# AdaLN transformer block: reworked activation quantizer, last-batch norm and down-projection tail, start-up transposes and schedule constants

A Trainium2 kernel in Tile, reviewed for correctness before it was run.

## The reference

~~~python
import numpy as np
import jax
import jax.numpy as jnp
def _softmax(x, axis=-1):
    return jax.nn.softmax(x, axis=axis)
def _gelu(x):
    return jax.nn.gelu(x, approximate=True)
def _silu(x):
    return jax.nn.silu(x)
def _sigmoid(x):
    return jax.nn.sigmoid(x)
def _layernorm(x, axis=-1, eps=1e-05):
    m = jnp.mean(x, axis=axis, keepdims=True)
    v = jnp.var(x, axis=axis, keepdims=True)
    return (x - m) / jnp.sqrt(v + eps)
def _scatter_add(tgt, idx, src, axis=0):
    return tgt.at[idx].add(src)
def _segment_sum(src, seg, n):
    return jax.ops.segment_sum(src, seg, n)
kernel_name = 'mk_adaln_d1_jaxref_r4_218331'
def setup_inputs(seed: int=0):
    np.random.seed(seed)
    _w = jnp.asarray
    def _L0_attn_setup():
        import jax, jax.numpy as jnp
        import numpy as np
        KEY_DIM = 16
        key = jax.random.key(seed)
        k1, k2, k3, k4, k5 = jax.random.split(key, 5)
        B, N, D, H, KD, VD = (2, 512, 256, 16, 16, 64)
        return {'x': jax.random.normal(k1, (B, N, D), dtype=jnp.float32), 'query_proj': jax.random.normal(k2, (H, KD, D), dtype=jnp.float32) * 0.02, 'key_proj': jax.random.normal(k3, (H, KD, D), dtype=jnp.float32) * 0.02, 'value_proj': jax.random.normal(k4, (H, VD, D), dtype=jnp.float32) * 0.02, 'output_proj': jax.random.normal(k5, (D, H, VD), dtype=jnp.float32) * 0.02}
    _L0_attn_in = _L0_attn_setup()
    def _L0_ffn_setup():
        import jax, jax.numpy as jnp
        import numpy as np
        BLOCK = 16
        _GRID = jnp.array([0.0, 0.5, 1.0, 1.5, 2.0, 3.0, 4.0, 6.0], dtype=jnp.float32)
        _MID = jnp.array([0.25, 0.75, 1.25, 1.75, 2.5, 3.5, 5.0], dtype=jnp.float32)
        def fp4_quant_dequant(x):
            shape = x.shape
            xb = x.reshape(shape[:-1] + (shape[-1] // BLOCK, BLOCK))
            scale = jnp.max(jnp.abs(xb), axis=-1, keepdims=True) / 6.0
            scale = jnp.maximum(scale, jnp.float32(1e-12))
            xn = xb / scale
            idx = jnp.searchsorted(_MID, jnp.abs(xn))
            q = _GRID[idx] * jnp.sign(xn) * scale
            return q.reshape(shape)
        def fp4_linear(x, w):
            xq = fp4_quant_dequant(x)
            wq = fp4_quant_dequant(w)
            return jnp.einsum('bsk,nk->bsn', xq, wq)
        key = jax.random.key(seed)
        k1, k2, k3, k4 = jax.random.split(key, 4)
        H, I = (256, 704)
        x = jax.random.normal(k1, (4, 1024, H), dtype=jnp.float32)
        w_gate = jax.random.normal(k2, (I, H), dtype=jnp.float32) * 0.02
        w_up = jax.random.normal(k3, (I, H), dtype=jnp.float32) * 0.02
        w_down = jax.random.normal(k4, (H, I), dtype=jnp.float32) * 0.02
        return {'x': x, 'w_gate': w_gate, 'w_up': w_up, 'w_down': w_down}
    _L0_ffn_in = _L0_ffn_setup()
    _L0_c = _w((lambda *s: np.random.randn(*s).astype(np.float32) * 0.05)(2, 256))
    _L0_wmod = _w((lambda *s: np.random.randn(*s).astype(np.float32) * 0.05)(256, 6 * 256) * 256 ** (-0.5))
    _d = {'L0_attn_x': _L0_attn_in['x'], 'L0_attn_query_proj': _L0_attn_in['query_proj'], 'L0_attn_key_proj': _L0_attn_in['key_proj'], 'L0_attn_value_proj': _L0_attn_in['value_proj'], 'L0_attn_output_proj': _L0_attn_in['output_proj'], 'L0_ffn_w_gate': _L0_ffn_in['w_gate'], 'L0_ffn_w_up': _L0_ffn_in['w_up'], 'L0_ffn_w_down': _L0_ffn_in['w_down'], 'L0_c': _L0_c, 'L0_wmod': _L0_wmod}
    _x0 = _d['L0_attn_x']
    _d['L0_attn_x'] = jax.random.normal(jax.random.fold_in(jax.random.key(seed), 1), (2, 2048, 256), dtype=_x0.dtype)
    del _x0
    return _d
def reference(L0_attn_x, L0_attn_query_proj, L0_attn_key_proj, L0_attn_value_proj, L0_attn_output_proj, L0_ffn_w_gate, L0_ffn_w_up, L0_ffn_w_down, L0_c, L0_wmod):
    def _L0_attn_ref(x, query_proj, key_proj, value_proj, output_proj):
        import jax, jax.numpy as jnp
        import numpy as np
        KEY_DIM = 16
        q = jnp.einsum('bnd,hkd->bnhk', x, query_proj)
        k = jnp.einsum('bnd,hkd->bnhk', x, key_proj)
        v = jnp.einsum('bnd,hvd->bnhv', x, value_proj)
        sim = jnp.einsum('bnkh,bmhk->bnhm', q, k)
        scale = jnp.asarray(1.0 / np.sqrt(KEY_DIM), dtype=sim.dtype)
        attn = jax.nn.softmax(sim * scale, axis=1)
        o = jnp.einsum('bnhm,bmhv->bnhv', attn, v)
        return jnp.einsum('bnhv,dhv->bnd', o, output_proj)
    def _L0_ffn_ref(x, w_gate, w_up, w_down):
        import jax, jax.numpy as jnp
        import numpy as np
        BLOCK = 16
        _GRID = jnp.array([0.0, 0.5, 1.0, 1.5, 2.0, 3.0, 4.0, 6.0], dtype=jnp.float32)
        _MID = jnp.array([0.25, 0.75, 1.25, 1.75, 2.5, 3.5, 5.0], dtype=jnp.float32)
        def fp4_quant_dequant(x):
            shape = x.shape
            xb = x.reshape(shape[:-1] + (shape[-1] // BLOCK, BLOCK))
            scale = jnp.max(jnp.abs(xb), axis=-1, keepdims=True) / 6.0
            scale = jnp.maximum(scale, jnp.float32(1e-12))
            xn = xb / scale
            idx = jnp.searchsorted(_MID, jnp.abs(xn))
            q = _GRID[idx] * jnp.sign(xn) * scale
            return q.reshape(shape)
        def fp4_linear(x, w):
            xq = fp4_quant_dequant(x)
            wq = fp4_quant_dequant(w)
            return jnp.einsum('bsk,nk->bsn', xq, wq)
        gate = fp4_linear(x, w_gate)
        y = fp4_linear(x, w_up)
        h = jax.nn.silu(gate) * y
        return fp4_linear(h, w_down)
    x = L0_attn_x
    mod = (_silu(L0_c) @ L0_wmod).reshape(L0_c.shape[0], 6, 1, -1)
    sa, ca, ga, sb, cb, gb = (mod[:, 0], mod[:, 1], mod[:, 2], mod[:, 3], mod[:, 4], mod[:, 5])
    ga = (2 * (ga >= 0) - 1) * jnp.maximum(jnp.abs(ga), 0.25)
    gb = (2 * (gb >= 0) - 1) * jnp.maximum(jnp.abs(gb), 0.25)
    h = _layernorm(x, axis=-1) * (1 + ca) + sa
    x = x + ga * _L0_attn_ref(h, L0_attn_query_proj, L0_attn_key_proj, L0_attn_value_proj, L0_attn_output_proj)
    h = _layernorm(x, axis=-1) * (1 + cb) + sb
    x = x + gb * _L0_ffn_ref(h, L0_ffn_w_gate, L0_ffn_w_up, L0_ffn_w_down)
    return x
_drawn_inputs = setup_inputs
def setup_inputs(seed=0):
    import zlib
    import numpy as np
    out = dict(_drawn_inputs(seed))
    spreads = {}
    factors = {'L0_attn_query_proj': 8.0,
     'L0_attn_key_proj': 8.0,
     'L0_attn_value_proj': 8.0,
     'L0_attn_output_proj': 8.0,
     'L0_ffn_w_gate': 7.731,
     'L0_ffn_w_up': 7.375,
     'L0_ffn_w_down': 7.314,
     'L0_c': 7.198,
     'L0_wmod': 7.369}
    for name, (base, spread) in spreads.items():
        noise = np.random.default_rng([zlib.crc32(name.encode()), seed]).standard_normal(out[name].shape)
        drawn = base * np.exp(spread * noise) if base else spread * noise
        out[name] = jnp.asarray(drawn.astype(out[name].dtype))
    for name, factor in factors.items():
        out[name] = (out[name] * factor).astype(out[name].dtype)
    return out
~~~

## The kernel before

This version passed the check below.

Parts that the change does not touch are left out, as marked.

~~~python
import heapq
from contextlib import ExitStack
from itertools import count
import concourse.bass as bass
import concourse.tile as tile
from concourse import mybir
from concourse.masks import make_identity
from concourse._compat import with_exitstack
F32 = mybir.dt.float32
F32R = mybir.dt.float32r
I32 = mybir.dt.int32
U32 = mybir.dt.uint32
AF = mybir.ActivationFunctionType
ALU = mybir.AluOpType
AX = mybir.AxisListType
PSUM = bass.MemoryType.PSUM
DRAM = bass.MemoryType.DRAM
P = 128
EPS = 1e-5
MISC = 1
AHEAD = 5
PPE = 0.12
CHANGE = 0.1
PDVE = 0.04
PACT = 0.05
LAG = 4.0
HALF = 0.22
WPACE = 0.5
NPACE = 0.2
FPACE = 0.4
FFN = 9
MODS_DUE = 3, 4.0
WEIGHTS_DUE = 6, 210
COPY_MARGIN = 0.5
QUANTIZE_MARGIN = 2
WEIGHTS_MARGIN = 3
TAIL_MARGIN = 1
PROJECT_DUE = -0.5, 1.2, 2, 2
NORM_DUE = -0.4, -0.2, 0.6
STATS_LEAD = 4
NORM_LEAD = 2.5
LAST_LEAD = 0.5
SPLIT = 1
MODS = ("ga", "sb", "cb", "gb")
class Op:
    def __init__(self, engine, cost, emit, delay=0.0, table=None, mode=None, port=False):
        self.engine, self.cost, self.emit = engine, cost, emit
        self.delay, self.table, self.mode = delay, table, mode
        self.port = port
class Either:
    def __init__(self, *ops):
        self.ops = ops
class Best(Either):
    def __init__(self, *ops, margin=0.0):
        self.ops, self.margin = ops, margin
class Free:
    def __init__(self, op):
        self.op = op
class Wait:
    def __init__(self, after=(), take=(), early=0.0):
        self.after, self.take, self.early = after, take, early
class Chain:
    def __init__(self, gen, due, pace):
        self.gen, self.due, self.pace = gen, due, pace
        self.base = 0.0
        self.end = 0.0
        self.engine = None
        self.what = None
class Order:
    SAME = {"PE": 0.0, "DVE": 0.16, "ACT": 0.13, "POOL": 0.12, "SP": 0.0}
    CROSS = 0.2
    TABLE = 1.3
    DRAIN = {"rows": 0.108, "columns": 0.098, "full": 0.1, None: 0.0}
    LOAD = {"rows": 0.107, "columns": 0.046, "full": 0.104}
    def __init__(self, rooms, ahead, patience):
# ... lines 76 to 82 left out
        self.mode = None
    def add(self, gen, due, pace=0.0):
        heapq.heappush(self.later, (due, next(self.seq), gen, pace))
    def signal(self, key, of=1, early=0.0):
        n, t = self.counts.get(key, (0, 0.0))
        n, t = n + 1, max(t, self.chain.end - early)
# ... lines 89 to 92 left out
    def give(self, name, n=1, place=0):
        for _ in range(n):
            heapq.heappush(self.rooms[name], (self.chain.end, place))
    def due(self, due):
        self.chain.due = due
    def advance(self, c, value=None):
# ... lines 99 to 193 left out
class Queue:
    def __init__(self, name, engine):
        self.name, self.engine = name, engine
    def __getattr__(self, method):
        f = getattr(self.engine, method)
        def make(*args, **kw):
            op = Op(self.name, *self.estimate(method, args, kw, lambda: f(*args, **kw)))
            op.port = self.name == "POOL" or self.name == "DVE" and self.shares(method, args, kw)
            return op
        return make
    @staticmethod
    def shares(method, args, kw):
        aps = [a for a in args if isinstance(a, bass.AP) and size(a) > 1]
        if any(a.space == PSUM for a in aps) or "accum_out" in kw:
            return False
        return len(aps) > 2 or method in ("tensor_scalar", "tensor_copy")
    def estimate(self, method, args, kw, emit):
# ... lines 211 to 215 left out
        if self.name == "PE":
# ... lines 217 to 224 left out
            if out.shape[0] <= 64:
                first = out.start_partition() == 0
                return (stream + 0.005 if first else 0.005), emit, 0.0, None, "columns"
            return stream + 0.005, emit, 0.0, None, "full"
        sb = all(a.space != PSUM for a in aps)
        if self.name == "ACT":
            t = 0.05 + n / 1200 + 0.04 * sb
            func = kw.get("func", args[2] if method == "activation" else None)
            table = {AF.Exp: "exp", AF.Silu: "silu"}.get(func)
            t += 0.093 * sum(isinstance(kw.get(k), bass.AP) for k in ("bias", "scale"))
            t += 0.17 * isinstance(kw.get("accum_out"), bass.AP)
            return t, emit, 0.0, table
        if self.name == "POOL":
            if method == "tensor_scalar":
                return 0.16 + 0.083 * len(aps[2:]) + n * 0.001, emit
            if n == 1:
                return 0.28, emit
            spread = any(len(a.ap) > 2 and a.ap[-1][0] == 0 for a in aps)
            return 0.08 + n * (0.0019 if spread else 0.0023), emit
        if method == "reciprocal":
            return 0.07 + n * 0.0063, emit
        scalars = method == "tensor_scalar" and len(aps) > 2
        fast = method in ("tensor_scalar", "tensor_copy") and sb and not scalars
        if fast:
            return 0.065 + n * 0.00052, emit
        if "accum_out" in kw:
            return 0.065 + 0.07 * scalars + n * 0.00104, emit, 0.05
        return 0.03 + 0.035 * (not sb) + 0.06 * (scalars and not sb) + n * 0.00104, emit
@with_exitstack
def adaln_block(
    ctx: ExitStack,
    tc: tile.TileContext,
    x_in: bass.AP,
    wq: bass.AP,
# ... lines 259 to 267 left out
):
    nc = tc.nc
    B, N, D = x_in.shape
    KD = 16
    H = wq.shape[1] // KD
    VD = wv.shape[1] // H
    I = w_gate.shape[0]
    KC = D // P
    NT = N // P
    NCH = N // 512
    NG = NT // 4
    HB = P // KD
    NB = H // HB
    NQUAD = H // 4
    QV = 4 * VD
    IH = I // 2
    IC = 6
    ROWS = -(-IH // 3)
    CHUNK = [IH - 2 * (IH // 3) if c % 3 == 2 else IH // 3 for c in range(IC)]
    CHUNK_AT = [sum(CHUNK[:c]) for c in range(IC)]
    BLK = 16
    SCALE = 1.0 / KD ** 0.5
    PER = H * NT
    T, V, A, G, S = (
# ... lines 292 to 307 left out
    )
    signal, give, due = order.signal, order.give, order.due
    const = ctx.enter_context(tc.tile_pool(name="const", bufs=1))
    xp = ctx.enter_context(tc.tile_pool(name="xp", bufs=6))
    dram = ctx.enter_context(tc.tile_pool(name="dram", bufs=1, space=DRAM))
    ps_o = ctx.enter_context(tc.tile_pool(name="ps_o", bufs=2, space=PSUM))
    ps_s = ctx.enter_context(tc.tile_pool(name="ps_s", bufs=1, space=PSUM))
    hp = ctx.enter_context(tc.tile_pool(name="hp", bufs=1))
    headp = ctx.enter_context(tc.tile_pool(name="headp", bufs=2))
    spool = ctx.enter_context(tc.tile_pool(name="spool", bufs=4))
    op_ = ctx.enter_context(tc.tile_pool(name="op", bufs=3))
    vp = ctx.enter_context(tc.tile_pool(name="vp", bufs=5))
    w2 = ctx.enter_context(tc.tile_pool(name="w2", bufs=2))
    small = ctx.enter_context(tc.tile_pool(name="small", bufs=6))
    def banks(place, name):
        return ps_s.tile([P, 2, 512], F32, tag=f"s{place}", name=name)
    def leave(place):
        give("s", place=place)
        give("misc")
    OTHER = ["s", "misc"]
    def either(first, second, margin):
        return Best(first, second, margin=COPY_MARGIN if margin is None else margin)
    def copy(dst, src, margin=None):
        return either(A.copy(dst, src), V.tensor_copy(dst, src), margin)
    def matmuls(dst, pairs):
        return [
            T.matmul(dst, lhsT=l, rhs=r, start=(k == 0), stop=(k == len(pairs) - 1))
            for k, (l, r) in enumerate(pairs)
        ]
    def twin(dst, pairs):
        return [
            T.matmul(
                dst[c : c + 64],
                lhsT=l[:, c : c + 64],
                rhs=r,
                start=(k == 0),
                stop=(k == len(pairs) - 1),
            )
            for k, (l, r) in enumerate(pairs)
            for c in (0, 64)
        ]
    xs = {}
    def x_src(b, g):
        return x_in[b, g * 512 : (g + 1) * 512, :].rearrange("(t p) d -> p t d", p=P)
    def x_tile(b, t):
        return xs[b, t // 4][:, t % 4, :]
    ca1_t = const.tile([P, KC, B], F32, tag="ca1_t", name="ca1_t")
    sa_t = const.tile([P, KC, B], F32, tag="sa_t", name="sa_t")
    mods = const.tile([P, B, 4, D], F32, tag="mods", name="mods")
    def mod(b, which):
        return mods[:, b, MODS.index(which), :]
    wqk_sb = const.tile([P, 2, KC, H * KD], F32, tag="wqk", name="wqk_sb")
    wg_t = const.tile([P, KC, I], F32, tag="wg_t", name="wg_t")
    wu_t = const.tile([P, KC, I], F32, tag="wu_t", name="wu_t")
    wd_t = const.tile([P, IC, D], F32, tag="wd_t", name="wd_t")
    cs = const.tile([P, KC, B], F32, tag="cs", name="cs")
    sig = const.tile([P, KC, B], F32, tag="sig", name="sig")
    wm_a = op_.tile([P, KC, 2 * D], F32, tag="o", name="wm_a")
    wm_b = op_.tile([P, KC, 4 * D], F32, tag="o", name="wm_b")
    wm_src = wmod.rearrange("(k p) n -> p k n", p=P)
    arrival = 2.5
    def first_load(queue, dst, src, key):
        nonlocal arrival
        queue.dma_start(dst, src)
        arrival += size(dst) * P * 4e-6 / 0.36
        order.done[key] = arrival
    for g in range(NG):
        xs[0, g] = xp.tile([P, 4, D], F32, tag="x", name=f"x0_{g}")
# ... lines 376 to 383 left out
    first_load(nc.scalar, wm_b, wm_src[:, :, 2 * D :], "wm_b")
    ident = const.tile([P, P], F32, tag="ident", name="ident")
    make_identity(nc, ident)
    magic = const.tile([P, 2], F32, tag="magic", name="magic")
    nc.gpsimd.memset(magic[:, 0:1], 1.5 * 2.0 ** 22)
    nc.gpsimd.memset(magic[:, 1:2], -1.5 * 2.0 ** 22)
    def mod_columns():
        yield Wait(["c"])
        yield A.activation(sig, cs, AF.Exp, scale=-1.0)
        yield V.tensor_scalar(sig, sig, 1.0, None, ALU.add)
        yield V.reciprocal(sig, sig)
        yield V.tensor_tensor(cs, cs, sig, ALU.mult)
        signal("cs")
        place, _ = yield Wait(["wm_a"], OTHER)
        ps = banks(place, "modt")[:, 0, 0 : 2 * KC * B].rearrange("p (j b) -> p j b", b=B)
        for j in range(2 * KC):
            yield Free(
                matmuls(
                    ps[:, j, :],
                    [(wm_a[:, k, j * P : (j + 1) * P], cs[:, k, :]) for k in range(KC)],
                )
            )
        give("osb")
        yield V.tensor_copy(sa_t, ps[:, 0:KC, :])
        yield V.tensor_scalar(ca1_t, ps[:, KC :, :], 1.0, None, ALU.add)
        leave(place)
        signal("sa")
    def mod_rows():
        yield Wait(["cs"], ["qm"])
        c = w2.tile([P, I], F32, tag="qm", name="csb")
        c = c[:, 0 : B * KC * P].rearrange("p (b k t) -> p b k t", b=B, k=KC)
# ... lines 415 to 418 left out
        for b in range(B):
            for j in range(2):
                yield Wait(take=["o"])
                ps = ps_o.tile([P, 512], F32, tag="o", name=f"modb{b}_{j}")
                for k, op in enumerate(
                    matmuls(
                        ps,
# ... lines 426 to 430 left out
                ):
                    yield Free(op)
                yield copy(
                    mods[:, b, 2 * j : 2 * j + 2, :], ps.rearrange("p (m d) -> p m d", d=D)
                )
                give("o")
        give("qm")
        give("osb")
        due(MODS_DUE[1])
        for b in range(B):
            yield V.tensor_scalar(mod(b, "cb"), mod(b, "cb"), 1.0, None, ALU.add)
            for g in ("ga", "gb"):
                yield Wait(take=["h"])
                t = w2.tile([P, D], F32, tag="h", name=f"{g}t{b}")
                yield V.tensor_scalar(t, mod(b, g), 0.0, 2.0, ALU.is_ge, ALU.mult)
                yield V.tensor_scalar(t, t, -1.0, None, ALU.add)
                yield V.tensor_tensor(mod(b, g), mod(b, g), t, ALU.mult)
                yield V.scalar_tensor_tensor(mod(b, g), mod(b, g), 0.25, t, ALU.max, ALU.mult)
                give("h")
        signal("mods")
    def ln_stats(x4, name):
        n = x4.shape[1]
        yield Wait(take=["ln"])
        mv = small.tile([P, 4, 2], F32, tag="mv", name=f"mv{name}", bufs=2)
        for t in range(n):
            st = small.tile([P, 6], F32, tag="bst", name=f"st{name}_{t}")
            yield Free(V.bn_stats(st, x4[:, t, :]))
            yield V.bn_aggr(mv[:, t, :], st)
        v, r, e, c = (
            small.tile([P, 4], F32, tag=f"ln{i}", name=f"ln{i}{name}", bufs=2)[:, 0:n]
            for i in range(4)
        )
        yield V.tensor_scalar(v, mv[:, 0:n, 1], EPS, None, ALU.add)
        yield V.tensor_scalar(r.bitcast(U32), v.bitcast(U32), 1, None, ALU.logical_shift_right)
        yield V.tensor_scalar(
# ... lines 466 to 468 left out
            yield V.tensor_tensor(e, r, r, ALU.mult)
            yield V.scalar_tensor_tensor(e, e, -0.5, v, ALU.mult, ALU.mult)
            if i < 2:
                yield V.scalar_tensor_tensor(r, e, 1.5, r, ALU.add, ALU.mult)
        yield V.scalar_tensor_tensor(e, e, 0.5, r, ALU.add, ALU.mult)
        yield V.tensor_tensor(r, r, e, ALU.add)
        yield V.scalar_tensor_tensor(c, mv[:, 0:n, 0], -1.0, r, ALU.mult, ALU.mult)
        return c, r
    def pool(*args, margin):
        if margin is None:
            return V.tensor_tensor(*args)
        return Best(G.tensor_tensor(*args), V.tensor_tensor(*args), margin=margin)
    def ln_apply(dst, x, j, c, r, margin=None):
        return either(
            A.activation(dst, x, AF.Identity, bias=c[:, j : j + 1], scale=r[:, j : j + 1]),
            V.tensor_scalar(dst, x, r[:, j : j + 1], c[:, j : j + 1], ALU.mult, ALU.add),
            margin,
        )
    SIXTH = 1.0 / 6.0
    EXPONENT = 0x7F800000
    def blocks(a):
        return a.rearrange("p (n k) -> p n k", k=BLK)
    def spread(s):
        return s[:, :].unsqueeze(2).to_broadcast([s.shape[0], s.shape[1], BLK])
    def scales(x3, nb, name):
        yield Wait(take=["qs"])
        am = small.tile([P, nb], F32, tag="am", name=f"am_{name}", bufs=3)
        s = small.tile([P, nb], F32, tag="qs", name=f"s_{name}", bufs=3)
        r = small.tile([P, nb], F32, tag="qr", name=f"r_{name}", bufs=3)
        yield V.tensor_reduce(am, x3, AX.X, ALU.max, apply_absolute_value=True)
        yield V.tensor_scalar(s, am, SIXTH, None, ALU.mult)
        yield V.scalar_tensor_tensor(r, s, -4.0, am, ALU.mult, ALU.add)
        yield V.scalar_tensor_tensor(r, s, -2.0, r, ALU.mult, ALU.add)
        yield V.scalar_tensor_tensor(s, r, SIXTH, s, ALU.mult, ALU.add)
        yield V.tensor_scalar(s, s, 1e-12, None, ALU.max)
        yield V.reciprocal(r, s)
        return s, r
    def quantize(a, nb, name, m, margin=None):
        a3 = blocks(a)
        s, r = yield from scales(a3, nb, name)
        yield V.tensor_scalar(r, r, 1.0 - 2.0 ** -23, None, ALU.mult)
        yield pool(a3, a3, spread(r), ALU.mult, margin=QUANTIZE_MARGIN if margin is None else None)
        yield V.tensor_scalar(m.bitcast(U32), a.bitcast(U32), EXPONENT, None, ALU.bitwise_and)
        yield either(
            [
                A.activation(m, m, AF.Relu, bias=magic[:, 1:2], scale=1.5 * 2.0 ** 22),
                A.activation(m, m, AF.Identity, bias=magic[:, 0:1]),
            ],
            V.tensor_scalar(m, m, 1.0, 1.5 * 2.0 ** 22, ALU.max, ALU.mult),
            margin,
        )
        yield pool(a, a, m, ALU.add, margin=QUANTIZE_MARGIN if margin is None else None)
        for args in ((a, a, m, ALU.subtract), (a3, a3, spread(s), ALU.mult)):
            op = G.tensor_tensor(*args)
            yield op if margin is None else Best(op, V.tensor_tensor(*args), margin=margin)
        give("qs")
    def quantize_exactly(x, i, u, name):
        n = x.shape[1] // 2
        nb = n // BLK
        xi = x[:, i * n : (i + 1) * n]
        s, r = yield from scales(blocks(xi), nb, f"{name}_{i}")
        yield Wait(take=["qm", "qm"])
        two = [w2.tile([P, 2, n], F32, tag="qm", name=f"qx{j}_{name}_{i}") for j in range(2)]
        ax, a = two[0][:, 0, :], two[0][:, 1, :]
        p, t = two[1][:, 0, :], two[1][:, 1, :]
        s_hi = small.tile([P, nb], F32, tag="qh", name=f"sh_{name}_{i}", bufs=2)
        s_lo = small.tile([P, nb], F32, tag="ql", name=f"sl_{name}_{i}", bufs=2)
        yield V.tensor_scalar(
            s_hi.bitcast(U32), s.bitcast(U32), 0xFFFFFFF8, None, ALU.bitwise_and
        )
        yield V.tensor_tensor(s_lo, s, s_hi, ALU.subtract)
        yield V.tensor_scalar(ax.bitcast(U32), xi.bitcast(U32), 0x7FFFFFFF, None, ALU.bitwise_and)
        yield pool(blocks(a), blocks(ax), spread(r), ALU.mult, margin=WEIGHTS_MARGIN)
        yield V.tensor_scalar(p.bitcast(U32), a.bitcast(U32), EXPONENT, None, ALU.bitwise_and)
        yield V.tensor_scalar(p, p, 1.0, 0.25, ALU.max, ALU.mult)
        yield pool(a, a, p, ALU.subtract, margin=WEIGHTS_MARGIN)
        yield V.scalar_tensor_tensor(a, p, 1.5 * 2.0 ** 24, a, ALU.mult, ALU.add)
        yield V.scalar_tensor_tensor(a, p, -1.5 * 2.0 ** 24, a, ALU.mult, ALU.add)
# ... lines 547 to 564 left out
        give("qs")
    def transpose_hidden(a, dst, name, margin=None):
        place, _ = yield Wait(take=OTHER)
        ps = banks(place, name)
# ... lines 569 to 588 left out
    def weight_rows(w, i, wt, name):
        yield Wait(take=["h2", "h2t"])
        a = w2.tile([P, I], F32, tag="h2", name=name)
# ... lines 592 to 602 left out
        u = w2.tile([P, IC * P], F32, tag="h2t", name=f"sp_{name}", bufs=1)
# ... lines 604 to 623 left out
    def weight_down(r):
        name = f"wd{r}"
        yield Wait(take=["h2", "h2t"])
        a = w2.tile([P, I], F32, tag="h2", name=name)
        yield S.dma_start(a, w_down[r * P : (r + 1) * P, :])
        u = w2.tile([P, IC * P], F32, tag="h2t", name=f"sp_{name}", bufs=1)
# ... lines 630 to 636 left out
    def norm(b, g):
# ... lines 638 to 640 left out
        else:
            yield Wait(["h free"], ["x"])
            x4 = xp.tile([P, 4, D], F32, tag="x", name=f"xt{b}_{g}")
            yield S.dma_start(x4, x_src(b, g))
        if b not in h_t:
            h_t[b] = hp.tile([P, KC, N], F32, tag="ht", name=f"ht{b}")
        c, r = yield from ln_stats(x4, f"a{b}_{g}")
        if b == 0:
            place, _ = yield Wait(["sa"], ["s", "e"])
            ps = banks(place, f"ht{b}_{g}")
            xn4 = spool.tile([P, N], F32, tag="e", name=f"xn{b}_{g}")
# ... lines 652 to 658 left out
        for j in range(4):
# ... lines 660 to 662 left out
            else:
                yield Wait(take=["h"])
                xn = w2.tile([P, D], F32, tag="h", name=f"xn{b}_{g}_{j}")
# ... lines 666 to 687 left out
        else:
            leave(place)
        signal(("ht", b, g))
    scratch = {}
# ... lines 692 to 694 left out
    def new_head(b, h):
        q = headp.tile([P, N // 2], F32R, tag="q", name=f"q{b}_{h}")
        k = headp.tile([P, N], F32R, tag="k", name=f"k{b}_{h}")
        heads[b, h] = (q, k)
    def stack_q(q, src, g, cols):
        for r in range(2):
            rows = slice(64 * g + 32 * r, 64 * g + 32 * (r + 1))
            yield Free(
                S.dma_start(
                    q[rows, cols].bitcast(F32),
                    src[:, r, :].unsqueeze(1).to_broadcast([KD, 2, src.shape[2]]),
                )
            )
    def stack_k(k, src, cols):
        for r in range(4):
            yield Free(S.dma_start(k[32 * r : 32 * (r + 1), cols].bitcast(F32), src))
    def qk(b, blk, i, n):
        room = "v" if (b, blk, i) == (0, 0, 1) else "st"
        place, _, _ = yield Wait([("ht", b, n), "wk" if i else "wq"], [*OTHER, room])
        if (b, i, blk) not in scratch:
            scratch[b, i, blk] = dram.tile(
                [P, 2, N], F32, tag=f"qk{i}_{blk}", name=f"scr{b}_{i}_{blk}"
            )
        ps = banks(place, f"qk{b}_{blk}_{i}_{n}")[:, 0, :]
        cols = slice(n * 512, (n + 1) * 512)
        pairs = [
            (wqk_sb[:, i, k, blk * P : (blk + 1) * P], h_t[b][:, k, cols]) for k in range(KC)
        ]
        if (b, blk) == (0, 0):
            for op in matmuls(ps, pairs):
                yield Free(op)
        else:
            ops = twin(ps, pairs)
            for k in range(KC):
                yield Free(ops[2 * k : 2 * k + 2])
        name = f"st{b}_{blk}_{i}_{n}"
        if room == "v":
            st = vp.tile([P, 4, QV], F32, tag="v", name=name).bitcast(F32R)
            st = st.rearrange("p (r u) n -> p r (u n)", r=2)
        else:
            st = w2.tile([P, 2, 512], F32R, tag="st", name=name)
        yield A.copy(st[:, 0, :], ps)
        yield V.tensor_tensor(st[:, 1, :], ps, st[:, 0, :], ALU.subtract)
        leave(place)
        st = st.bitcast(F32)
        if (b, blk) == (0, 0):
# ... lines 741 to 771 left out
    def load_wv(b, q):
        yield Wait(take=["wv"])
        wvs[b, q] = op_.tile([P, KC, QV], F32, tag="wv", name=f"wv{b}_{q}", bufs=2)
# ... lines 775 to 778 left out
    def values(b, q, g):
        yield Wait([("ht", b, g), ("wv", b, q)], ["v"])
        v = vs[b, q, g] = vp.tile([P, 4, QV], F32, tag="v", name=f"v{b}_{q}_{g}")
# ... lines 782 to 832 left out
    def step(i, b, h, m):
        yield Wait([("s", i, 0)], ["e"])
        e = spool.tile([P, N], F32, tag="e", name=f"e{b}_{h}_{m}")
        mn = small.tile([P, 3], F32, tag="mn", name=f"mn{b}_{h}_{m}")
# ... lines 837 to 850 left out
        z = small.tile([P, 1], F32, tag="z", name=f"z{b}_{h}_{m}")
        yield G.tensor_scalar(mn[:, 2:3], mn[:, 0:1], mn[:, 1:2], 1.0, ALU.min, ALU.mult)
        yield A.activation(e, e, AF.Exp, bias=mn[:, 2:3], scale=-1.0, accum_out=z)
        rz = small.tile([P, 1], F32, tag="rz", name=f"rz{b}_{h}_{m}")
        yield V.reciprocal(rz, z)
        yield Wait([("v", b, h // 4, m // 4)])
        vn = small.tile([P, VD], F32, tag="vn", name=f"vn{b}_{h}_{m}")
# ... lines 858 to 868 left out
        for j in range(2):
            if i > 0:
                yield Wait([("w", i - 1, j)])
            if m == 0:
                yield Wait(take=["o"])
                o_acc[b, h, j] = ps_o.tile([P, 512], F32, tag="o", name=f"o{b}_{h}_{j}")
# ... lines 875 to 891 left out
    def take_out(b, h):
        for j in range(2):
            yield Wait([("o", b, h, j)])
            if j == 0 and h % 2 == 0:
                yield Wait(take=["osb"])
                o_sb[b, h // 2] = op_.tile([P, N], F32, tag="o", name=f"osb{b}_{h // 2}")
# ... lines 898 to 906 left out
    def load_wo(b, q):
        yield Wait(["mods"], ["wo"])
        w = wos[b, q] = op_.tile([P, 2, D], F32, tag="wo", name=f"wo{b}_{q}", bufs=2)
# ... lines 910 to 942 left out
    def project_last(b, q, t, n):
# ... lines 944 to 953 left out
        else:
            ps = ps_o.tile([P, 512], F32, tag="o", name=name)
        for j in range(n):
            yield Free(
                matmuls(
                    ps[:, j * D : (j + 1) * D],
# ... lines 960 to 966 left out
        yield V.tensor_tensor(x2, ps[:, 0 : n * D].rearrange("p (j d) -> p j d", d=D), x2, ALU.add)
        give(room, place=place)
        for j in range(n):
            signal(("out", b, q, t + j))
    def load_x(b, g):
        yield Wait(take=["x"])
        xs[b, g] = xp.tile([P, 4, D], F32, tag="x", name=f"x{b}_{g}")
        yield S.dma_start(xs[b, g], x_src(b, g))
        signal(("x", b, g))
    lns = {}
    def lns_of(t):
        return t - t % 4 if t > 3 else min(t, 1)
    def ffn_stats(b, t, n):
        yield Wait([("out", b, NQUAD - 1, t + j) for j in range(n)])
        x4 = xs[b, t // 4][:, t % 4 : t % 4 + n, :]
        c, r = yield from ln_stats(x4, f"f{b}_{t}")
        for j in range(n):
            lns[b, t + j] = (c, r, j, n)
        signal(("ln", b, t))
    def ffn_apply(h, b, t, margin=None):
        c, r, j, n = lns[b, t]
        yield ln_apply(h, x_tile(b, t), j, c, r, margin)
        if signal(("applied", b, t - j), of=n):
            give("ln")
        for which, op in (("cb", ALU.mult), ("sb", ALU.add)):
            args = h, h, mod(b, which), op
            op = G.tensor_tensor(*args)
            yield op if margin is None else Best(op, V.tensor_tensor(*args), margin=margin)
    def finish(ps, y, place, b, t):
        yield V.tensor_tensor(y, ps[:, 0:D], mod(b, "gb"), ALU.mult)
        leave(place)
        yield G.tensor_tensor(y, y, x_tile(b, t), ALU.add)
        if signal(("x done", b, t // 4), of=4):
            give("x")
        yield S.dma_start(out[b, t * P : (t + 1) * P, :], y)
    def ffn(b, t):
        yield Wait([("ln", b, t - t % 4), "weights", "mods"], ["h", "qm"])
        h = w2.tile([P, D], F32, tag="h", name=f"h{b}_{t}")
        yield from ffn_apply(h, b, t)
        m = w2.tile([P, I], F32, tag="qm", name=f"mh{b}_{t}")
        yield from quantize(h, D // BLK, f"h{b}_{t}", m[:, 0:D])
        give("qm")
        place, _, _ = yield Wait(take=[*OTHER, "hqt"])
        ps = banks(place, f"hq{b}_{t}")[:, 0, :]
        yield [
            T.transpose(ps[:, k * P : (k + 1) * P], h[:, k * P : (k + 1) * P], ident)
            for k in range(KC)
        ]
        give("h")
        ht = w2.tile([P, KC, P], F32, tag="hqt", name=f"hqt{b}_{t}", bufs=1)
        yield copy(ht, ps[:, 0:D].rearrange("p (k t) -> p k t", t=P))
        leave(place)
        place, _, _ = yield Wait(take=[*OTHER, "h2"])
        h2 = w2.tile([P, I], F32, tag="h2", name=f"h2_{b}_{t}")
        cols = [slice(c * IH, (c + 1) * IH) for c in range(2)]
# ... lines 1022 to 1041 left out
        m = w2.tile([P, I], F32, tag="qm", name=f"m{b}_{t}")
        yield from quantize(h2, I // BLK, f"g{b}_{t}", m)
        give("qm")
        yield Wait(take=["h2t"])
        h2t = w2.tile([P, IC, P], F32, tag="h2t", name=f"h2t{b}_{t}", bufs=1)
        yield from transpose_hidden(h2, h2t, f"h2t{b}_{t}")
        give("h2")
        place, _ = yield Wait(take=OTHER)
        ps = banks(place, f"dn{b}_{t}")[:, 0, :]
        ops = twin(ps[:, 0:D], down_pairs(h2t, wd_t))
        for c in range(IC):
            yield Free(ops[2 * c : 2 * c + 2]) if c else ops[0:2]
        y = h2t[:, 0 : D // P, :].rearrange("p c t -> p (c t)")
        yield from finish(ps, y, place, b, t)
        give("h2t")
    tails = {}
    def silu_table():
        yield Wait([("w", len(steps) - 1, 0)])
        yield A.activation(sig[:, :, 0], sig[:, :, 0], AF.Silu)
    def weight_tail():
        yield Wait(["weights"], ["head"])
        w = headp.tile([P, N], F32R, tag="k", name="wdb").bitcast(F32)
        tails["w"] = w[:, 0 : IC * D].rearrange("p (c d) -> p c d", d=D)
        for c, n in enumerate(CHUNK):
            yield Free(
                G.tensor_tensor(tails["w"][0:n, c, :], wd_t[0:n, c, :], mod(B - 1, "gb")[0:n], ALU.mult)
            )
        signal("wdb")
    def down(ps, h2t, wd):
        return matmuls(ps[:, 0:D], down_pairs(h2t, wd))
    def down_pairs(h2t, wd):
        return [(h2t[0:n, c, :], wd[0:n, c, :]) for c, n in enumerate(CHUNK)]
    def tail_norm(b, t, n):
        margin = 0.0 if t < 2 else TAIL_MARGIN
        yield Wait([("ln", b, lns_of(t))], ["v"])
        w = vp.tile([P, 2, 2, D], F32, tag="v", name=f"w{b}_{t}")
        for j in range(n):
            yield from ffn_apply(w[:, 0, j, :], b, t + j, margin)
        h, m = (w[:, i, 0:n].rearrange("p j d -> p (j d)") for i in range(2))
        yield from quantize(h, n * D // BLK, f"h{b}_{t}", m, margin)
        for j in range(n):
            tails[b, t + j] = (w, j, n)
            signal(("normed", b, t + j))
    def tail(b, t):
        yield Wait([("normed", b, t)], ["o"])
        order.step = max(order.step, order.chain.due)
        w, j, n = tails[b, t]
        ps = ps_o.tile([P, 512], F32, tag="o", name=f"hq{b}_{t}")
        yield [
            T.transpose(ps[:, k * P : (k + 1) * P], w[:, 0, j, k * P : (k + 1) * P], ident)
            for k in range(KC)
        ]
        yield copy(w[:, 1, j, :], ps[:, 0:D], TAIL_MARGIN if t > 1 else 0.0)
        give("o")
        _, *places = yield Wait(take=["e", "s", "s"])
        e = spool.tile([P, N], F32, tag="e", name=f"e{b}_{t}")
        pg, pu = (banks(place, f"p{n}{b}_{t}") for n, place in zip("gu", places))
        split = t >= NT - SPLIT
        cols = [0, IH, I]
        parts = [(ps, wt, c) for ps, wt in ((pg, wg_t), (pu, wu_t)) for c in range(2)]
        if split:
            for c in range(2):
                order.add(tail_part(b, t, c, e, pg[:, c], pu[:, c], places), order.chain.due)
            parts = [parts[i] for i in (0, 2, 1, 3)]
        for ps, wt, c in parts:
# ... lines 1107 to 1114 left out
            )
            signal(("up", b, t, ps is pu, c))
            signal(("up", b, t, ps is pu), of=2)
        if signal(("w used", b, t - j), of=n):
            give("v")
        if split:
            return
        h2 = e[:, 0:I].rearrange("p (c n) -> p c n", c=2)
        yield Wait([("up", b, t, False)])
        yield Free(A.activation(h2, pg[:, :, 0:IH], AF.Silu))
        give("s", place=places[0])
        yield Wait([("up", b, t, True)])
        yield V.tensor_tensor(h2, pu[:, :, 0:IH], h2, ALU.mult)
        give("s", place=places[1])
        yield from quantize(e[:, 0:I], I // BLK, f"g{b}_{t}", e[:, I : 2 * I], TAIL_MARGIN)
        h2t = e[:, N - IC * P : N].rearrange("p (c t) -> p c t", t=P)
        yield from transpose_hidden(e, h2t, f"h2t{b}_{t}", TAIL_MARGIN)
        yield Wait(["wdb"], ["o"])
        ps = ps_o.tile([P, 512], F32, tag="o", name=f"dn{b}_{t}")
        for c, op in enumerate(down(ps, h2t, tails["w"])):
            yield Free(op) if c else op
        give("e")
        yield from tail_out(b, t, ps)
    def tail_out(b, t, ps):
        yield Wait(take=["h"])
        y = w2.tile([P, D], F32, tag="h", name=f"y{b}_{t}")
        yield V.tensor_tensor(y, ps[:, 0:D], x_tile(b, t), ALU.add)
        give("o")
        yield S.dma_start(out[b, t * P : (t + 1) * P, :], y)
        give("h")
    def tail_part(b, t, i, e, pg, pu, places):
        lo, n = i * IH, IH
        h2, m = e[:, lo : lo + n], e[:, I + lo : I + lo + n]
        h2t = e[:, N - (i + 1) * 3 * P : N - i * 3 * P].rearrange("p (c t) -> p c t", t=P)
        yield Wait([("up", b, t, False, i)])
        yield A.activation(h2, pg[:, 0:n], AF.Silu)
        yield Wait([("up", b, t, True, i)])
        yield V.tensor_tensor(h2, pu[:, 0:n], h2, ALU.mult)
        if signal(("part", b, t), of=2):
            for place in places:
                give("s", place=place)
        yield from quantize(h2, n // BLK, f"g{b}_{t}_{i}", m, 0.0)
        place, _ = yield Wait(take=OTHER)
        ps = banks(place, f"h2t{b}_{t}_{i}")[:, 0, :]
        yield transpose_half(ps, e, i)
        yield copy(h2t[0:ROWS], half_of(ps), 0.0)
        leave(place)
        if i == 0:
            yield Wait(["wdb"], ["o"])
            tails["o", b, t] = ps_o.tile([P, 512], F32, tag="o", name=f"dn{b}_{t}")
        else:
            yield Wait([("down", b, t)])
        ps = tails["o", b, t]
        for c, r in enumerate(CHUNK[3 * i : 3 * i + 3]):
            yield T.matmul(
                ps[:, 0:D],
                lhsT=h2t[0:r, c, :],
                rhs=tails["w"][0:r, 3 * i + c, :],
                start=(i == 0 and c == 0),
                stop=(i == 1 and c == 2),
            )
        signal(("down", b, t))
        if i == 1:
            give("e")
            yield from tail_out(b, t, ps)
    add = order.add
    add(mod_columns(), -60)
    add(mod_rows(), MODS_DUE[0])
    for g in range(NG):
        add(norm(0, g), -50 + 3 * g)
        for i in range(2):
            add(qk(0, 0, i, g), -49 + 3 * g + i)
    add(load_wv(0, 0), -40)
    for g in range(NG):
        add(values(0, 0, g), -5 if g == 0 else 4 * g - 3)
    steps = [(b, h, m) for b in range(B) for h in range(H) for m in range(NT)]
    for i, (b, h, m) in enumerate(steps):
        add(scores(i, b, h, m), i)
        add(step(i, b, h, m), i)
        if m == NT - 1:
            add(take_out(b, h), i - 4)
        if m == 2 and i + NT < len(steps):
            add(load_head(*steps[i + NT - m][0:2]), i)
    def spread_over(chains, first, last, pace=0.0):
        for n, c in enumerate(chains):
            add(c, first + n * (last - first) / len(chains), pace)
    spread_over([qk(0, 1, i, n) for n in range(NCH) for i in range(2)], 16, 6 * NT)
    weights = [
        weight_rows(w, i, wt, f"{nm}{i}")
# ... lines 1204 to 1207 left out
    for b in range(B):
        s0 = b * PER
        if b > 0:
            spread_over([norm(b, g) for g in range(NG)], s0 - 62, s0 - 36, NPACE)
            spread_over([qk(b, 0, i, n) for n in range(NCH) for i in range(2)], s0 - 36, s0 - 14)
            spread_over([qk(b, 1, i, n) for n in range(NCH) for i in range(2)], s0 + 16, s0 + 6 * NT)
            spread_over([load_x(b, g) for g in range(NG)], s0 + 2 * NT, s0 + 3 * NT)
# ... lines 1215 to 1257 left out
def kernel(**inputs):
# ... lines 1259 to 1265 left out
    B, N, D = x.shape
    H, VD = g["L0_attn_value_proj"].shape[:2]
# ... lines 1268 to 1281 left out
    for name, a in laid.items():
        a = _np.ascontiguousarray(a)
        arrays[f"in_{name}_dram"] = a
        args.append(
            nc.dram_tensor(f"in_{name}_dram", a.shape, _mybir.dt.from_np(a.dtype), kind="ExternalInput").ap()
        )
    args.append(nc.dram_tensor("out_0_dram", (B, N, D), F32, kind="ExternalOutput").ap())
# ... lines 1289 to 1293 left out
~~~

## The change

The change shortens the critical start and end of the block. Idle-time transposes keep the PE active before the first real matmuls, and the first head's key projections are spread out to just before the key blocks that need them. In the last batch the layernorm and modulation become two fused VectorE instructions, and the residual is added on the PE by an identity matmul that opens the down-projection group. The activation quantizer takes its reciprocal straight from the block maximum, so the scale correction runs beside the multiply. Cost estimates and due times are retuned to match.

~~~diff
--- before.py
+++ after.py
@@ -28,18 +28,20 @@
 WPACE = 0.5
 NPACE = 0.2
 FPACE = 0.4
 FFN = 9
-MODS_DUE = 3, 4.0
+MODS_DUE = 5, 6.0
+BUSY = 64, 16
 WEIGHTS_DUE = 6, 210
 COPY_MARGIN = 0.5
 QUANTIZE_MARGIN = 2
 WEIGHTS_MARGIN = 3
-TAIL_MARGIN = 1
-PROJECT_DUE = -0.5, 1.2, 2, 2
+TAIL_MARGIN = 0.5
+MAGIC_MARGIN = 2.0
+PROJECT_DUE = -0.5, 0.0, 0.2, 0.4
 NORM_DUE = -0.4, -0.2, 0.6
 STATS_LEAD = 4
-NORM_LEAD = 2.5
+NORM_LEAD = 3.5
 LAST_LEAD = 0.5
 SPLIT = 1
 MODS = ("ga", "sb", "cb", "gb")
 class Op:
@@ -248,9 +250,10 @@
         if fast:
             return 0.065 + n * 0.00052, emit
         if "accum_out" in kw:
             return 0.065 + 0.07 * scalars + n * 0.00104, emit, 0.05
-        return 0.03 + 0.035 * (not sb) + 0.06 * (scalars and not sb) + n * 0.00104, emit
+        pointer = 0.05 if method == "scalar_tensor_tensor" and len(aps) > 3 else 0.0
+        return 0.067 + pointer + 0.06 * (scalars and not sb) + n * 0.00104, emit
 @with_exitstack
 def adaln_block(
     ctx: ExitStack,
     tc: tile.TileContext,
@@ -328,11 +331,11 @@
     def either(first, second, margin):
         return Best(first, second, margin=COPY_MARGIN if margin is None else margin)
     def copy(dst, src, margin=None):
         return either(A.copy(dst, src), V.tensor_copy(dst, src), margin)
-    def matmuls(dst, pairs):
+    def matmuls(dst, pairs, first=True):
         return [
-            T.matmul(dst, lhsT=l, rhs=r, start=(k == 0), stop=(k == len(pairs) - 1))
+            T.matmul(dst, lhsT=l, rhs=r, start=(first and k == 0), stop=(k == len(pairs) - 1))
             for k, (l, r) in enumerate(pairs)
         ]
     def twin(dst, pairs):
         return [
@@ -386,15 +389,22 @@
     make_identity(nc, ident)
     magic = const.tile([P, 2], F32, tag="magic", name="magic")
     nc.gpsimd.memset(magic[:, 0:1], 1.5 * 2.0 ** 22)
     nc.gpsimd.memset(magic[:, 1:2], -1.5 * 2.0 ** 22)
+    def busy(n, after):
+        place, _ = yield Wait(after, OTHER)
+        ps = banks(place, f"busy{n}")
+        for _ in range(n):
+            yield Free(T.transpose(ps[:, 0, 0:P], ident, ident))
+        leave(place)
     def mod_columns():
         yield Wait(["c"])
         yield A.activation(sig, cs, AF.Exp, scale=-1.0)
         yield V.tensor_scalar(sig, sig, 1.0, None, ALU.add)
         yield V.reciprocal(sig, sig)
         yield V.tensor_tensor(cs, cs, sig, ALU.mult)
         signal("cs")
+        due(-60)
         place, _ = yield Wait(["wm_a"], OTHER)
         ps = banks(place, "modt")[:, 0, 0 : 2 * KC * B].rearrange("p (j b) -> p j b", b=B)
         for j in range(2 * KC):
             yield Free(
@@ -403,10 +413,10 @@
                     [(wm_a[:, k, j * P : (j + 1) * P], cs[:, k, :]) for k in range(KC)],
                 )
             )
         give("osb")
-        yield V.tensor_copy(sa_t, ps[:, 0:KC, :])
-        yield V.tensor_scalar(ca1_t, ps[:, KC :, :], 1.0, None, ALU.add)
+        yield A.copy(sa_t, ps[:, 0:KC, :])
+        yield Free(A.activation(ca1_t, ps[:, KC :, :], AF.Identity, bias=1.0))
         leave(place)
         signal("sa")
     def mod_rows():
         yield Wait(["cs"], ["qm"])
@@ -447,9 +457,9 @@
                 yield V.tensor_tensor(mod(b, g), mod(b, g), t, ALU.mult)
                 yield V.scalar_tensor_tensor(mod(b, g), mod(b, g), 0.25, t, ALU.max, ALU.mult)
                 give("h")
         signal("mods")
-    def ln_stats(x4, name):
+    def ln_stats(x4, name, centre=False):
         n = x4.shape[1]
         yield Wait(take=["ln"])
         mv = small.tile([P, 4, 2], F32, tag="mv", name=f"mv{name}", bufs=2)
         for t in range(n):
@@ -471,8 +481,10 @@
             if i < 2:
                 yield V.scalar_tensor_tensor(r, e, 1.5, r, ALU.add, ALU.mult)
         yield V.scalar_tensor_tensor(e, e, 0.5, r, ALU.add, ALU.mult)
         yield V.tensor_tensor(r, r, e, ALU.add)
+        if centre:
+            return mv[:, :, 0], r
         yield V.scalar_tensor_tensor(c, mv[:, 0:n, 0], -1.0, r, ALU.mult, ALU.mult)
         return c, r
     def pool(*args, margin):
         if margin is None:
@@ -485,8 +497,9 @@
             margin,
         )
     SIXTH = 1.0 / 6.0
     EXPONENT = 0x7F800000
+    SMALLEST = 5.999999976025183e-12
     def blocks(a):
         return a.rearrange("p (n k) -> p n k", k=BLK)
     def spread(s):
         return s[:, :].unsqueeze(2).to_broadcast([s.shape[0], s.shape[1], BLK])
@@ -504,19 +517,30 @@
         yield V.reciprocal(r, s)
         return s, r
     def quantize(a, nb, name, m, margin=None):
         a3 = blocks(a)
-        s, r = yield from scales(a3, nb, name)
-        yield V.tensor_scalar(r, r, 1.0 - 2.0 ** -23, None, ALU.mult)
+        yield Wait(take=["qs"])
+        am = small.tile([P, nb], F32, tag="am", name=f"am_{name}", bufs=3)
+        s = small.tile([P, nb], F32, tag="qs", name=f"s_{name}", bufs=3)
+        r = small.tile([P, nb], F32, tag="qr", name=f"r_{name}", bufs=3)
+        q = small.tile([P, nb], F32, tag="qq", name=f"q_{name}", bufs=2)
+        yield V.tensor_reduce(am, a3, AX.X, ALU.max, apply_absolute_value=True)
+        yield V.tensor_scalar(am, am, SMALLEST, None, ALU.max)
+        yield V.reciprocal(r, am)
+        yield Free(V.tensor_scalar(s, am, SIXTH, None, ALU.mult))
+        yield V.tensor_scalar(r, r, 6.0 - 3 * 2.0 ** -21, None, ALU.mult)
+        yield V.scalar_tensor_tensor(q, s, -4.0, am, ALU.mult, ALU.add)
         yield pool(a3, a3, spread(r), ALU.mult, margin=QUANTIZE_MARGIN if margin is None else None)
+        yield Free(V.scalar_tensor_tensor(q, s, -2.0, q, ALU.mult, ALU.add))
         yield V.tensor_scalar(m.bitcast(U32), a.bitcast(U32), EXPONENT, None, ALU.bitwise_and)
+        yield Free(V.scalar_tensor_tensor(s, q, SIXTH, s, ALU.mult, ALU.add))
         yield either(
             [
                 A.activation(m, m, AF.Relu, bias=magic[:, 1:2], scale=1.5 * 2.0 ** 22),
                 A.activation(m, m, AF.Identity, bias=magic[:, 0:1]),
             ],
             V.tensor_scalar(m, m, 1.0, 1.5 * 2.0 ** 22, ALU.max, ALU.mult),
-            margin,
+            margin if margin is None else MAGIC_MARGIN,
         )
         yield pool(a, a, m, ALU.add, margin=QUANTIZE_MARGIN if margin is None else None)
         for args in ((a, a, m, ALU.subtract), (a3, a3, spread(s), ALU.mult)):
             op = G.tensor_tensor(*args)
@@ -708,9 +732,9 @@
     def stack_k(k, src, cols):
         for r in range(4):
             yield Free(S.dma_start(k[32 * r : 32 * (r + 1), cols].bitcast(F32), src))
     def qk(b, blk, i, n):
-        room = "v" if (b, blk, i) == (0, 0, 1) else "st"
+        room = "v" if (b, blk) == (0, 0) and (i == 1 or n % 2) else "st"
         place, _, _ = yield Wait([("ht", b, n), "wk" if i else "wq"], [*OTHER, room])
         if (b, i, blk) not in scratch:
             scratch[b, i, blk] = dram.tile(
                 [P, 2, N], F32, tag=f"qk{i}_{blk}", name=f"scr{b}_{i}_{blk}"
@@ -978,21 +1002,19 @@
         return t - t % 4 if t > 3 else min(t, 1)
     def ffn_stats(b, t, n):
         yield Wait([("out", b, NQUAD - 1, t + j) for j in range(n)])
         x4 = xs[b, t // 4][:, t % 4 : t % 4 + n, :]
-        c, r = yield from ln_stats(x4, f"f{b}_{t}")
+        c, r = yield from ln_stats(x4, f"f{b}_{t}", centre=b == B - 1)
         for j in range(n):
             lns[b, t + j] = (c, r, j, n)
         signal(("ln", b, t))
-    def ffn_apply(h, b, t, margin=None):
+    def ffn_apply(h, b, t):
         c, r, j, n = lns[b, t]
-        yield ln_apply(h, x_tile(b, t), j, c, r, margin)
+        yield ln_apply(h, x_tile(b, t), j, c, r)
         if signal(("applied", b, t - j), of=n):
             give("ln")
         for which, op in (("cb", ALU.mult), ("sb", ALU.add)):
-            args = h, h, mod(b, which), op
-            op = G.tensor_tensor(*args)
-            yield op if margin is None else Best(op, V.tensor_tensor(*args), margin=margin)
+            yield G.tensor_tensor(h, h, mod(b, which), op)
     def finish(ps, y, place, b, t):
         yield V.tensor_tensor(y, ps[:, 0:D], mod(b, "gb"), ALU.mult)
         leave(place)
         yield G.tensor_tensor(y, y, x_tile(b, t), ALU.add)
@@ -1066,18 +1088,36 @@
             yield Free(
                 G.tensor_tensor(tails["w"][0:n, c, :], wd_t[0:n, c, :], mod(B - 1, "gb")[0:n], ALU.mult)
             )
         signal("wdb")
-    def down(ps, h2t, wd):
-        return matmuls(ps[:, 0:D], down_pairs(h2t, wd))
+    def down(ps, h2t, wd, first=True):
+        return matmuls(ps[:, 0:D], down_pairs(h2t, wd), first)
     def down_pairs(h2t, wd):
         return [(h2t[0:n, c, :], wd[0:n, c, :]) for c, n in enumerate(CHUNK)]
+    def residual(ps, b, t):
+        return T.matmul(ps[:, 0:D], lhsT=ident, rhs=x_tile(b, t), start=True, stop=False)
     def tail_norm(b, t, n):
         margin = 0.0 if t < 2 else TAIL_MARGIN
         yield Wait([("ln", b, lns_of(t))], ["v"])
         w = vp.tile([P, 2, 2, D], F32, tag="v", name=f"w{b}_{t}")
         for j in range(n):
-            yield from ffn_apply(w[:, 0, j, :], b, t + j, margin)
+            mean, r, k, of = lns[b, t + j]
+            h, x = w[:, 0, j, :], x_tile(b, t + j)
+            yield Free(
+                V.scalar_tensor_tensor(
+                    h, x, mean[:, k : k + 1], mod(b, "cb"), ALU.subtract, ALU.mult
+                )
+            )
+            signal(("centred", b, t + j))
+        for j in range(n):
+            mean, r, k, of = lns[b, t + j]
+            h = w[:, 0, j, :]
+            yield Wait([("centred", b, t + j)])
+            yield Free(
+                V.scalar_tensor_tensor(h, h, r[:, k : k + 1], mod(b, "sb"), ALU.mult, ALU.add)
+            )
+            if signal(("applied", b, t + j - k), of=of):
+                give("ln")
         h, m = (w[:, i, 0:n].rearrange("p j d -> p (j d)") for i in range(2))
         yield from quantize(h, n * D // BLK, f"h{b}_{t}", m, margin)
         for j in range(n):
             tails[b, t + j] = (w, j, n)
@@ -1130,16 +1170,17 @@
         h2t = e[:, N - IC * P : N].rearrange("p (c t) -> p c t", t=P)
         yield from transpose_hidden(e, h2t, f"h2t{b}_{t}", TAIL_MARGIN)
         yield Wait(["wdb"], ["o"])
         ps = ps_o.tile([P, 512], F32, tag="o", name=f"dn{b}_{t}")
-        for c, op in enumerate(down(ps, h2t, tails["w"])):
-            yield Free(op) if c else op
+        yield Free(residual(ps, b, t))
+        for op in down(ps, h2t, tails["w"], first=False):
+            yield Free(op)
         give("e")
         yield from tail_out(b, t, ps)
     def tail_out(b, t, ps):
         yield Wait(take=["h"])
         y = w2.tile([P, D], F32, tag="h", name=f"y{b}_{t}")
-        yield V.tensor_tensor(y, ps[:, 0:D], x_tile(b, t), ALU.add)
+        yield copy(y, ps[:, 0:D], TAIL_MARGIN)
         give("o")
         yield S.dma_start(out[b, t * P : (t + 1) * P, :], y)
         give("h")
     def tail_part(b, t, i, e, pg, pu, places):
@@ -1161,30 +1202,33 @@
         leave(place)
         if i == 0:
             yield Wait(["wdb"], ["o"])
             tails["o", b, t] = ps_o.tile([P, 512], F32, tag="o", name=f"dn{b}_{t}")
+            yield Free(residual(tails["o", b, t], b, t))
         else:
             yield Wait([("down", b, t)])
         ps = tails["o", b, t]
         for c, r in enumerate(CHUNK[3 * i : 3 * i + 3]):
             yield T.matmul(
                 ps[:, 0:D],
                 lhsT=h2t[0:r, c, :],
                 rhs=tails["w"][0:r, 3 * i + c, :],
-                start=(i == 0 and c == 0),
+                start=False,
                 stop=(i == 1 and c == 2),
             )
         signal(("down", b, t))
         if i == 1:
             give("e")
             yield from tail_out(b, t, ps)
     add = order.add
+    add(busy(BUSY[0], []), -70)
     add(mod_columns(), -60)
+    add(busy(BUSY[1], ["sa"]), -51)
     add(mod_rows(), MODS_DUE[0])
     for g in range(NG):
         add(norm(0, g), -50 + 3 * g)
-        for i in range(2):
-            add(qk(0, 0, i, g), -49 + 3 * g + i)
+        add(qk(0, 0, 0, g), -49 + 3 * g)
+        add(qk(0, 0, 1, g), -48 if g == 0 else 4 * g - 3.5)
     add(load_wv(0, 0), -40)
     for g in range(NG):
         add(values(0, 0, g), -5 if g == 0 else 4 * g - 3)
     steps = [(b, h, m) for b in range(B) for h in range(H) for m in range(NT)]
~~~

## The check

The check is the build for the chip, then a run in the instruction-level simulator with its race detector on. The run must end, and the outputs must be finite and agree with the reference within bounds. The ways it can end:

A. it passes
B. a data race: two accesses to the same memory (SBUF, PSUM or DRAM) that nothing orders, a PSUM bank conflict among them
C. a semaphore race: a wait that different increments can meet, or an increment or clear that is not ordered with a wait and can change what the wait sees
D. deadlock or hang: instructions wait on each other for ever, whether the build finds the cycle, the simulator stops, or the run times out
E. NaN or inf turns up in an output or on the way
F. wrong values: finite, but they differ from the reference by more than the check allows
G. a read of memory that was never written or still holds another tile's data, or an access out of bounds
H. the build refuses the kernel: no space, an operand or instruction that the hardware rules do not allow, or a check of the builder such as low-precision accumulation
I. the chip stops the program with an error

## The review, before the run

**PSUM group with the residual (first risk).** `residual` writes `ps[:, 0:D]` with `start=True, stop=False`. All six down matmuls then use `start=False`, through `first=False` in `tail` and literally in `tail_part`. The Trainium skill's PSUM page says a first matmul with the flag clears the bits over the bank and the quadrants it writes. The residual covers 128 partitions and 256 columns, exactly the region the later matmuls add to. Each "o" tile is one bank, so no other group shares it.
- In the split tile, only `i == 0` emits the residual. `i == 1` waits on `("down", b, t)`, so the order is residual, chunks 0–2, chunks 3–5.
- `tails["w"]` already holds `wd * gb`, so the sum is x + gb·ffn. `tail_out` now only copies it, and x is not added twice.
- `x_tile` was written by `project_last` before the statistics were taken.

**Warm-up transposes.** `busy` writes `ps[:, 0, 0:P]` 64 and 16 times, and nothing reads it. All writers are on the PE. The room is taken with `OTHER` and returned by `leave(place)`. `ident` is produced on GpSimd, and Tile orders that read.

**Statistics kept longer.** With `centre`, `mv[:, :, 0]` stays live until the first fused instruction of each tile has run. `mv` is allocated after `take=["ln"]`, and "ln" is returned only on the last `("applied", …)` signal, after the second loop. `mv` has two buffers, as do `ln0`–`ln3`. The unused `c` tile is never written, so it needs no slot. Only `ffn` still calls `ffn_apply` with the (c, r) form. Its wait on `t - t % 4` does not fit `lns_of`, which suggests it serves only earlier batches.

**Fused norm.** (x − mean)·(1+cb), then ·r + sb, equals the old expression. Index `k` selects the right column, and `cb` already includes the one.

**Quantizer numerics.**
- `6.0 - 3 * 2.0 ** -21` is representable and equals 6(1 − 2⁻²²). The scaled maximum therefore stays below 6 and rounds to 6, and exact ties fall downward as `searchsorted` does.
- The scale correction (am − 4s − 2s)/6 + s is unchanged.
- The floor on `am` is 6e-12, which gives a scale of 1e-12 and a finite reciprocal.
- `s` is final before `spread(s)` reads it.

**New tag `qq`.** It has `bufs=2`, while `qs` has three buffers. Three quantizers could be between the first write and last read of `q`. The third write then waits for a slot. The earlier chains' remaining steps need no new tile and no data from the third chain, so no cycle forms as long as VectorE's order does not put the third write ahead of both earlier chains' last reads of `q`.

**SBUF space.** Visible pools per partition:

| Pool | Bytes |
|---|---|
| const | 30368 |
| xp | 24576 |
| hp | 16384 |
| headp | 24576 |
| spool | 32768 |
| op | 32768 |
| vp | 20480 |
| w2 | 25600 |
| small, before | about 4736 |

The sum is 212256. `qq` adds 2 × 192, giving 212640. The skill's SBUF page leaves about 208 KiB. It fits by about 200 bytes if the omitted lines allocate nothing large.

**Deferred keys.** `qk(0, 0, 1, g)` for g > 0 is now due at 4g − 3.5, before key block 4g is scored. The wait inside `scores` is not shown. If it covers the whole head, the schedule builder must admit a chain due at 8.5 while step 0 waits. If it is per chunk, as for `("v", b, h // 4, m // 4)`, it is sound. "v" demand peaks at three value groups, one key chunk and the fourth value group, which is five of five, and the key chunk's hold is transient. The query path through `vp` gives the same [P, 2, 512] F32R view that keys already used. This is the place that deserves the least trust.

**Activation with `bias=1.0`.** The ScalarE page of the skill allows an immediate bias. The operands are fp32, and the PSUM read is ordered by Tile.

**Schedule constants.** They reorder emission; the margins also choose between engines, and `BUSY` sets the number of warm-up transposes. The change adds no unpaired take or give of a room.

Chances: A 77%, B 2%, C 1%, D 6%, E 1%, F 4%, G 3%, H 5%, I 1%.

Forecast: A

## The result

The version passed the check. It also gave the right result on a Trainium2 chip.

## Which parts matter

Each of these was run through the same check:

- the change without its part at lines 475 to 518 (from `yield V.scalar_tensor_tensor(c, mv[:, 0:n, 0], -1.0, r, ALU.mult, ALU.`) of the kernel before: gave wrong values ("output 0 (2, 2048, 256): relative error 1.035e-01 (under 2e-2 is asked for); farthest at (1, 1151, 234): 12.38747787475586 for 5.3898539543151855")

## Why

**The contract of `ln_stats` (settled in part by a run).** The callee and caller changed together. With `centre`, `ln_stats` ends in `return mv[:, :, 0], r`, the plain mean. `tail_norm` then computes (x − mean)·(1 + cb) with `ALU.subtract, ALU.mult`, and h·r + sb with `ALU.mult, ALU.add`.

The run that dropped the part at lines 475 to 518 lost that early return, while the argument and the new `tail_norm` stayed. By the code, `ln_stats` then still returns c = −mean·r. The first instruction subtracts that value, giving x + mean·r. After the multiply by r, each normalised value is off by mean·r·(1 + r), times 1 + cb.

The shapes and slots still agree, so nothing stops; the run gave wrong values with relative error 1.035e-01. Its farthest element is at (1, 1151, 234), in batch 1, the only batch for which `centre=b == B - 1` is true when B is 2.

The same part held the new quantizer. Leaving it out restores the older quantizer, which passed in the kernel before with the same signature. The missing return is therefore the likely cause, but no run separates the two pieces.

**Lifetime of the mean.** `mv` has two buffers and is now read in the first loop of `tail_norm`, after `ln_stats` has returned. For the last batch's norm, room "ln" is given back at `if signal(("applied", b, t + j - k), of=of):`, behind the last instruction that uses `r`. Tile orders reuse of the slot on top of that. The unused `c` tile is never written in this branch and takes no slot.

**The residual in PSUM.** `residual` opens the bank with `start=True, stop=False` on 128 partitions and 256 columns. Every down matmul of `tail` and `tail_part` follows with `start=False` on the same region; the one in `ffn` keeps its own start in another tile. In the split tile only `i == 0` emits it, and the second half sits behind `yield Wait([("down", b, t)])`.

The Trainium skill's PSUM page says that a start clears the written bits over the bank and the written quadrants. On the chip, a start left on the first down matmul would therefore overwrite x, and the output would lack the residual (not run). An addition of `x_tile` left in `tail_out` would count x twice (not run).

**The quantizer.** `s` takes its last write from `V.scalar_tensor_tensor(s, q, SIXTH, s, ALU.mult, ALU.add)`, which the generator yields before the `spread(s)` multiply. `SMALLEST` is applied to `am` before the reciprocal, so an all-zero block gives no infinity. The factor `6.0 - 3 * 2.0 ** -21` is 6(1 − 2⁻²²), so exact ties fall to the lower grid point. With a plain 6.0, a tie such as 0.75 would round to even and go up (not run). How far that would move the error is not known.

**Slots and space.** The build accepted the new tag `qq`, so it fits, and no slot cycle was found. The review's count of the visible pools is 212640 bytes. Two more buffers of 192 bytes would pass the about 208 KiB it took as the limit (not run).

**Not settled.** The check does not show whether the `busy` transposes help. The skill's TensorE page says that transpose mode does not count as PE-busy in the same way. The margins of the deferred key chunks are not shown either, only that this schedule completes.

## On a chip

This version also gave the right result on a Trainium2 chip, so the value question is closed for that run. In the new down group the residual's `start=True` clears the written bits that earlier groups left in its bank, by the code and the skill's PSUM page. The speed gained from the warm-up and the new due times is shown by nothing above.

## The review in hindsight

The forecast was right. The steps that decided it were the pairing of one `start=True` with six `start=False` matmuls, and the check that the fused norm "equals the old expression". The second is the likely place of the wrong values in the partial run, though the review gave it two sentences and did not say that callee and caller must change together.

One argument is weaker than it reads. The review says of `ffn`: "Its wait on `t - t % 4` does not fit `lns_of`, which suggests it serves only earlier batches." In `lns_of`, every t above 3 gives t − t % 4, the same key. The two differ only for t = 1, 2 and 3, where `lns_of` gives 1. The mismatch still speaks against serving those tiles of the last batch through `ffn`, but says nothing of later tiles, which would have read the mean as a bias in `ln_apply`. The pass, not that argument, settles it.

The place named as least trusted, the deferred keys, held.

## What to carry to other kernels

When a helper gains a mode that returns a different quantity under the same shape, check each caller's sign and scaling against the branch it will get: the run with one side missing stopped on nothing but the comparison of values. When an accumulation group gets a new opener, confirm that it covers every partition and column that the later matmuls are to add to, and that no later matmul starts afresh in its bank and quadrants before the group is finished. When a statistic is read later than before, find the line that gives its slot back.
